# A change to a kernel

A Trainium2 kernel in raw Bass. Each change is traced through the code before it is run; then its result is given, and at the end why.

## The inputs

From the reference program:

~~~python
kernel_name = 'mk_metaformer_d1_conv_nchw512_r4_1ee51f'
~~~

The reference program's inputs, by name, type and shape:

~~~text
x: float32 [16, 128, 16, 16]
L0_conv_w_pw1: float32 [256, 128]
L0_conv_w_pw2: float32 [128, 256]
L0_conv_star_scale: float32 [1]
L0_conv_star_bias: float32 [1]
L0_conv_rw_fc1_w: float32 [64, 128, 1, 1]
L0_conv_rw_fc1_b: float32 [64]
L0_conv_rw_conv_w: float32 [64, 64, 1, 1]
L0_conv_rw_conv_b: float32 [64]
L0_conv_rw_fc2_w: float32 [1024, 64, 1, 1]
L0_conv_rw_fc2_b: float32 [1024]
L0_conv_sp_fc1_w: float32 [64, 128, 3, 3]
L0_conv_sp_fc1_b: float32 [64]
L0_conv_sp_fc2_w: float32 [1024, 64, 3, 3]
L0_conv_sp_fc2_b: float32 [1024]
L0_conv_complex_weights: float32 [16, 9, 4, 2]
L0_conv_spatial_weights: float32 [16, 16, 4]
L0_ffn_gate_w: float32 [8, 128]
L0_ffn_w1: float32 [8, 384, 128]
L0_ffn_w3: float32 [8, 384, 128]
L0_ffn_w2: float32 [8, 128, 384]
~~~

## The kernel

This version passes the check below. Parts that the changes do not touch are left out, as marked.

~~~python
from contextlib import ExitStack
import numpy as np
import concourse.bass as bass
from concourse import mybir
ALU = mybir.AluOpType
ACT = mybir.ActivationFunctionType
AX = mybir.AxisListType
F32 = mybir.dt.float32
F32R = mybir.dt.float32r
I32 = mybir.dt.int32
U32 = mybir.dt.uint32
F16 = mybir.dt.float16
ds = bass.ds
P = 128
DIM = 128
MED = 2 * DIM
NF = 4
SIZE = 16
FS = SIZE // 2 + 1
PIX = SIZE * SIZE
BATCH = 16
PAIRS = BATCH // 2
HALF = 64
TAPS = 9
PAD = SIZE + 2
NTOK = BATCH * PIX
TILES = NTOK // P
E = 8
HID = 384
HC = HID // P
SLOT_TILES = 2 * TILES + E
BUFS = 8
AHEAD = 5
X_CHUNKS = (0, 4, 12, 20, TILES)
GROUPS = 4
GCOLS = 2 * TILES // GROUPS
LN_C_EPS = 1e-6
LN_T_EPS = 1e-5
def fourier_tables():
# ... lines 40 to 44 left out
    def at(ky, kx):
        return (ky % SIZE) * FS + kx
    for par in range(2):
# ... lines 48 to 52 left out
        for n, (ky, kx) in enumerate(full):
# ... lines 54 to 59 left out
            if kx in (0, 8):
                terms = [(at(ky, kx), 0.5, 0.5), (at(-ky, kx), 0.5, -0.5)]
            else:
                terms = [(at(ky, kx), 1.0, 1.0)]
            for b, cr, ci in terms:
# ... lines 65 to 68 left out
        for n, (ky, kx) in enumerate(real):
            row = (len(full) + n) if n < 2 else (64 + len(full) + n - 2)
            cs = np.cos((2 * np.pi / SIZE) * (ky * h + kx * w)).ravel()
            forward[par, :, row] = cs
            inverse[par, row] = cs / PIX
            sel[0, 0, at(ky, kx), par, row] = 1.0
    inverse = np.concatenate([inverse, inverse * np.array([1.0, -1.0])[:, None, None]], axis=2)
    sel = sel.transpose(2, 0, 1, 3, 4).reshape(SIZE * FS, 2, 4, P)
    return (forward.transpose(1, 0, 2).astype(np.float32), inverse.transpose(1, 0, 2).astype(np.float32),
            np.ascontiguousarray(sel.astype(np.float32)))
def wait_done(eng, sem, count):
    if isinstance(count, int) and count <= 0:
        return
    eng.wait_ge(sem, count)
def wait_apart(eng, sem, count):
    if not isinstance(count, int):
        count = eng.to_reg(count)
        eng.wait_ge(sem, 1)
    wait_done(eng, sem, count)
def pair_loop(eng, step):
    step(0, 0)
    step(1, 1)
    with eng.Fori(1, PAIRS // 2 - 1) as n:
        for u in range(2):
            step(n * 2 + u, u)
    step(PAIRS - 2, 0)
    step(PAIRS - 1, 1)
def filter_loop(eng, step):
    for i in range(3):
        step(i, i % 2)
    with eng.Fori(1, PAIRS // 2 - 1) as n:
        for k in range(2):
            step(n * 2 + 1 + k, 1 - k)
    step(PAIRS - 1, 1)
def tile_loop(eng, step):
    for b in range(BUFS):
        step(b, b)
    with eng.Fori(1, SLOT_TILES // BUFS - 1) as n:
        for b in range(BUFS):
            step(n * BUFS + b, b)
    for b in range(BUFS):
        step(SLOT_TILES - BUFS + b, b)
def first(i):
    return isinstance(i, int) and i == 0
def last(i, n):
    return isinstance(i, int) and i == n - 1
def deferred(i):
    return isinstance(i, int) and i >= PAIRS - 2
def flat(ap):
    return ap.rearrange("p a n -> p (a n)")
def metaformer(nc, io):
    with ExitStack() as ctx:
        def sb(name, shape, dt=F32):
            return ctx.enter_context(nc.sbuf_tensor(name, shape, dt))
        tn_dram = nc.dram_tensor("tn_dram", (NTOK, DIM), F32).ap()
        y_dram = nc.dram_tensor("y_dram", (2 * NTOK + SLOT_TILES * P, DIM), F32).ap()
# ... lines 125 to 148 left out
        T = sb("T", [P, TILES, DIM])
        mix = sb("mix", [P, 2, TILES])
        idx_gather = sb("idx_gather", [P, SLOT_TILES], U32)
        idx_scatter = sb("idx_scatter", [P, SLOT_TILES], U32)
        tile_experts = sb("tile_experts", [1, SLOT_TILES // BUFS], I32)
        logits = sb("logits", [P, TILES, E])
        st6 = sb("st6", [P, 2, 4, 6])
# ... lines 156 to 164 left out
        rows = sb("rows", [P, 3, PAIRS, SIZE])
        tap_sum = sb("tap_sum", [P, 3, 3, PAIRS])
        tap_k = sb("tap_k", [P, 5, P])
        rw_k = sb("rw_k", [P, P])
        lg = sb("lg", [P, 2, NF, 2, BATCH])
        lmax = sb("lmax", [P, 2, 32])
        lsum = sb("lsum", [P, 2, 32])
        r_hl = sb("r_hl", [P, 2, 2, P], F32R)
        RS = sb("RS", [P, 2, 2, PAIRS, P], F32R)
        q_i32 = sb("q_i32", [P, 2 * TILES], I32)
        q_i32b = sb("q_i32b", [P, 2 * TILES], I32)
        q_e32 = sb("q_e32", [P, E], I32)
        spec = sb("spec", [P, 2, PAIRS, 512])
        shared = sb("shared", [P, 7680])
        rw2 = sb("rw2", [P, NF * MED])
        idx_g = [sb(f"idx_g{u}", [P, 4], U32) for u in range(2)]
        idx_s = [sb(f"idx_s{u}", [P, 4], U32) for u in range(2)]
        with nc.sbuf_tensor("star", [P, 2, PAIRS, 512], F32) as star, nc.sbuf_tensor("buf", [P, 8, 512], F32) as buf:
            pass
        w_lo = sb("w_lo", [P, 8192], F32R)
        w3_hi = sb("w3_hi", [P, E * HID], F32R)
        xgt_hl = sb("xgt_hl", [P, 2, 2, P], F32R)
        relu_x, sq_x = buf[:, 0:2, :], buf[:, 2:4, :]
        fold = [[buf[:, 4 + 2 * u + e, :] for e in range(2)] for u in range(2)]
        vt_c = [[buf[:, 2 * u + m, :] for m in range(2)] for u in range(2)]
        tnt = [buf[:, 4, :], buf[:, 5, :]]
        sp2 = shared[:, 0:5 * NF * MED].rearrange("p (t n) -> p t n", t=5)
        sel, sel_b = spec[:, 0, PAIRS - 2:PAIRS, :], spec[0:SIZE * FS - P, 1, PAIRS - 2:PAIRS, :]
        def area(tensor, first_col):
            at = [first_col]
            def take(n):
                a = tensor[:, at[0]:at[0] + n]
                at[0] += n
                assert at[0] <= tensor.shape[1]
                return a
            return take
# ... lines 201 to 231 left out
        ff = area(shared[:, :], 0)
        xg, yo = ([ff(P) for _ in range(BUFS)] for _ in range(2))
        xgt = [[xgt_hl[:, u, h] for h in range(2)] for u in range(2)]
        silu, hid, hidt = ([ff(HID), ff(HID)] for _ in range(3))
        w1_hl = (RS[:].rearrange("p c g b m -> p (c g b m)")[:, 0:E * HID], w_lo[:, 0:E * HID])
        w3_hl = (w3_hi[:, :], w_lo[:, E * HID:2 * E * HID])
        cc = area(star_area, 0)
        ya, yb = ([cc(512) for _ in range(4)] for _ in range(2))
        bank = [ctx.enter_context(nc.psum_tensor(f"bank{n}", [P, 512], F32)) for n in range(8)]
        ps_tr, ps_r, ps_pw, ps_x, ps_conv = bank[0], bank[1], bank[2:4], bank[4:6], bank[6:8]
        ps_w, ps_v, ps_y = bank[0:3], (bank[3:5], bank[5:7]), bank[7]
        ps_tot, ps_rank, ps_idx = bank[0], bank[1], bank[2]
        p_x, p_y, p_h1, p_h3, p_ht = bank[0], bank[1], bank[2:4], bank[4:6], bank[6:8]
        S = {n: ctx.enter_context(nc.semaphore(n)) for n in (
            "ident_in consts_in tab_in x_in0 x_in1 x_in2 x_in3 route_in w1_in w3_in w2_in w_hi w_lo pad_zero coef_zero mhalf_set coef_ps "
            "coef_hi coef_lo coef_in a_stats a_aggr a_eps a_rstd a_norm a_tr a_xc a_xp a_pw a_conv a_rw1 a_relu_s "
            "a_relu_r a_rw2 a_rsum a_rows a_relu a_sq a_star a_fold a_dft a_spec r_cols r_full r_taps r_mm "
            "r_log r_max r_sub r_exp r_sum r_rec r_norm r_tr r_hi r_lo r_rows b_w b_sw b_p b_cross b_u b_y "
            "b_vt b_vts b_w2 b_t b_stats b_aggr b_eps b_rstd b_norm b_tn0 b_tn1 b_tr b_tnt "
            "b_gate b_logit q_iota q_tri q_dve q_ready q_exp_done q_count q_ranks q_oh_tile q_oh_ready q_oh_used q_idx_done "
            "q_tables g_idx s_idx f_tr f_xh f_xt f_h f_silu f_act f_ht f_hts f_y f_ys "
            "c_in0 c_in1 c_in2 c_in3 rs_zero k_zero w_zero r_cat c_sum c_done out_sent").split()}
        S.update({f"{n}{b}": ctx.enter_context(nc.semaphore(f"{n}{b}")) for n in ("g_x", "y_out") for b in range(BUFS)})
        def star_at(j, i):
            return flat(star[:, j, ds(i, 1), :])
        def spec_at(lo, hi, e, i):
            return flat(spec[lo:hi, e, ds(i, 1), :])
        def tokens(i):
            return T[:, ds(i * 4, 4), :]
        def routing_rows(eng, kind):
            eng.wait_ge(S["r_hi"], 1)
            eng.wait_ge(S["r_lo"], 1)
            eng.wait_ge(S["rs_zero"], 1)
            for r in range(4):
                row = 16 * (1 - kind) + 4 * r
                eng.dma_start(RS[row:row + 4].rearrange("f c g b m -> f (c g b) m").bitcast(F32),
                              r_hl[:, r % 2, kind, :].bitcast(F32)).then_inc(S["r_rows"], 16)
        CONSTS = 16 * 14
        block = ctx.enter_context(nc.Block())
        @block.sync
        def _(sp):
            x_tiles = io["x"].rearrange("(t p) c -> p t c", p=P)
            consts = ((), ((wp1, "wp1"), (sp1, "sp1")), ((fwd, "fwd"),), ())
            for c in range(4):
                for dst, name in consts[c]:
                    sp.dma_start(dst[:], io[name]).then_inc(S["consts_in"], 16)
                t = X_CHUNKS[c]
                sp.dma_start(T[:, t:X_CHUNKS[c + 1], :], x_tiles[:, t:X_CHUNKS[c + 1], :]).then_inc(S[f"x_in{c}"], 16)
            for dst, name in ((inv, "inv"), (wp2, "wp2"), (route_b, "route_b"),
                              (sw_rows, "sw_rows"), (cw_a, "cw_a"), (cw_b, "cw_b")):
                sp.dma_start(dst[:], io[name]).then_inc(S["tab_in"], 16)
            sp.wait_ge(S["w_zero"], 3)
            sp.dma_start(gate[:, 0:E], io["gate"]).then_inc(S["tab_in"], 16)
            sp.dma_start(sel, io["sel_a"]).then_inc(S["tab_in"], 16)
            sp.dma_start(sel_b, io["sel_b"]).then_inc(S["tab_in"], 16)
            sp.dma_start(sp2[0:HALF, 0:5], io["sp2_even"]).then_inc(S["route_in"], 16)
            sp.dma_start(sp2[HALF:P, 0:4], io["sp2_odd"]).then_inc(S["route_in"], 16)
            for g in range(2):
                sp.dma_start(rw2[HALF * g:HALF * g + HALF], io["rw2"]).then_inc(S["route_in"], 16)
            sp.wait_ge(S["coef_zero"], 1)
            sp.wait_ge(S["coef_hi"], 2)
            sp.wait_ge(S["coef_lo"], 2)
            for r in range(4):
                sp.dma_start(coef[4 * r:4 * r + 4, 0:4, :].bitcast(F32), coef_hl[:, r // 2, 0:4 * P].rearrange(
                    "f (c k) -> f c k", c=4).bitcast(F32)).then_inc(S["coef_in"], 16)
                sp.dma_start(coef[16 + 4 * r:20 + 4 * r, 4:6, :].bitcast(F32), coef_hl[:, r // 2, 4 * P:4 * P + PIX].rearrange(
                    "f (c k) -> f c k", c=2).bitcast(F32)).then_inc(S["coef_in"], 16)
            routing_rows(sp, 0)
            def store_tn(i, u):
                sp.wait_ge(S["b_norm"], i + 1)
                sp.dma_start(tn_dram[ds(i * (4 * P), 4 * P), :].rearrange("(q p) d -> p q d", p=P),
                             xn[:, u, :, :]).then_inc(S[f"b_tn{u}"], 16)
            pair_loop(sp, store_tn)
            sp.wait_ge(S["b_u"], 2 * PAIRS)
            sp.dma_start(w1s, io["w1"]).then_inc(S["w1_in"], 16)
            sp.dma_start(w3s, io["w3"]).then_inc(S["w3_in"], 16)
            sp.wait_ge(S["b_cross"], 2 * PAIRS)
            sp.dma_start(w2s, io["w2"]).then_inc(S["w2_in"], 16)
            for b in range(BUFS):
                sp.wait_ge(S[f"y_out{b}"], 16 * (SLOT_TILES // BUFS))
            y_tok = y_dram[0:2 * NTOK, :].rearrange("(k t p) d -> k p t d", k=2, p=P)
            for i in range(PAIRS):
                u = i % 4
                wait_done(sp, S["c_done"], i - 3)
                sp.dma_start(ya[u].rearrange("p (t d) -> p t d", t=4), y_tok[0, :, 4 * i:4 * i + 4, :])\
                    .then_inc(S[f"c_in{u}"], 16)
                sp.dma_start(yb[u].rearrange("p (t d) -> p t d", t=4), y_tok[1, :, 4 * i:4 * i + 4, :])\
                    .then_inc(S[f"c_in{u}"], 16)
        @block.gpsimd
        def _(pool):
# ... lines 322 to 330 left out
            pool.affine_select(out=tri[:, :], in_=tri[:, :], compare_op=ALU.is_gt, fill=0.0, base=0,
                               pattern=[[1, P]], channel_multiplier=-1).then_inc(S["q_tri"], 1)
            pool.memset(RS[:].rearrange("p c g b m -> p (c g b m)").bitcast(F32), 0.0).then_inc(S["rs_zero"], 1)
            pool.memset(tap_k[:].rearrange("p t b -> p (t b)"), 0.0).then_inc(S["k_zero"], 1)
            pool.memset(rw_k[:, :], 0.0).then_inc(S["k_zero"], 1)
            pool.wait_ge(S["mhalf_set"], 1)
            def inv_std(aggr, added, done, eps, i, u):
                wait_apart(pool, S[aggr], i + 1)
                pool.tensor_scalar(var_eps[:, u, :], mv[:, u, :, 1], eps, None, ALU.add).then_inc(S[added], 1)
                wait_apart(pool, S[added], i + 1)
                pool.tensor_tensor(rstd[:, u, :], var_eps[:, u, :], mhalf[:, :], ALU.pow).then_inc(S[done], 1)
            def border(i, u):
                wait_apart(pool, S["a_xc"], i + 1)
                wait_done(pool, S["a_conv"], i - 1)
                pool.tensor_copy(xp[:, u, :, 1:SIZE + 1, 1:SIZE + 1],
                                 xc[:, u, :].rearrange("p (g a b) -> p g a b", g=2, a=SIZE)).then_inc(S["a_xp"], 1)
            def fold_rows(i, u):
                pool.wait_ge(S["a_star"], i * 2 + 2)
                wait_done(pool, S["a_dft"], i * 2 - 2)
                pool.tensor_tensor(fold[u][0], star_at(0, i), star_at(1, i), ALU.add).then_inc(S["a_fold"], 1)
                pool.tensor_tensor(fold[u][1], star_at(0, i), star_at(1, i), ALU.subtract)\
                    .then_inc(S["a_fold"], 1)
            def phase_a(i, u):
                if not last(i, PAIRS):
                    inv_std("a_aggr", "a_eps", "a_rstd", LN_C_EPS, i + 1, 1 - u)
                if not deferred(i):
                    fold_rows(i, u)
                if not last(i, PAIRS):
                    border(i + 1, 1 - u)
            inv_std("a_aggr", "a_eps", "a_rstd", LN_C_EPS, 0, 0)
            pool.wait_ge(S["pad_zero"], 1)
            border(0, 0)
            pair_loop(pool, phase_a)
            fold_rows(PAIRS - 2, 0)
            fold_rows(PAIRS - 1, 1)
            pool.wait_ge(S["a_conv"], PAIRS)
            pool.wait_ge(S["r_taps"], 2)
            for ap, pat, base, cm in (
                    (q_rev.rearrange("p (t e) -> p t e", e=E), [[0, TILES], [-1, E]], E, 0),
                    (id_row, [[P, GCOLS]], 1, 1),
                    (slot_row, [[1, P], [0, GCOLS]], 0, 0),
                    (tile_row, [[1, SLOT_TILES], [0, GCOLS]], 0, 0),
                    (q_offset.rearrange("p (g j) -> p g j", g=GROUPS), [[GCOLS * P, GROUPS], [0, SLOT_TILES]], 0, 0),
                    (q_trash, [[P, SLOT_TILES]], 2 * NTOK + 1, 1),
                    (q_jtok.rearrange("p (e j) -> p e j", e=E), [[0, E], [P, SLOT_TILES]], 0, 0)):
                pool.iota(ap, pat, base=base, channel_multiplier=cm,
                          allow_small_or_imprecise_dtypes=True).then_inc(S["q_iota"], 1)
            pool.memset(q_one, 1.0).then_inc(S["q_iota"], 1)
            for b in range(BUFS):
                pool.memset(q_power[:, b::BUFS], float(E ** b)).then_inc(S["q_iota"], 1)
            def spatial(i, u):
                for j in range(2):
                    pool.wait_ge(S["b_sw"], i * 2 + j + 1)
                    wait_done(pool, S["b_vt"], i * 2 - 2)
                    pool.tensor_tensor(u_c[u][j], star_at(j, i), sw_c[j], ALU.mult).then_inc(S["b_u"], 1)
            def spectral(i, u):
                for e in range(2):
                    pool.wait_ge(S["b_cross"], i * 2 + e + 1)
                    wait_done(pool, S["b_vt"], i * 2 - 2)
                    pool.tensor_tensor(y_c[u][e], prod[e], cross[e], ALU.add).then_inc(S["b_y"], 1)
            def phase_b(i, u):
                if not last(i, PAIRS):
                    spatial(i + 1, 1 - u)
                if not first(i):
                    inv_std("b_aggr", "b_eps", "b_rstd", LN_T_EPS, i - 1, 1 - u)
                if not last(i, PAIRS):
                    spectral(i + 1, 1 - u)
            spatial(0, 0)
            spectral(0, 0)
            filter_loop(pool, phase_b)
            inv_std("b_aggr", "b_eps", "b_rstd", LN_T_EPS, PAIRS - 1, 1)
            for n, (w, hl) in enumerate(((w1s, w1_hl), (w3s, w3_hl))):
                pool.wait_ge(S["w_hi"], n + 1)
                pool.tensor_tensor(hl[1], w, hl[0].bitcast(F32), ALU.subtract).then_inc(S["w_lo"], 1)
            pool.wait_ge(S["q_tables"], 1)
            for u in range(2):
                pool.wait_ge(S[f"b_tn{u}"], 16 * (PAIRS // 2))
            def gather(j, b):
                quad, col = b // 4, b % 4
                wait_apart(pool, S["f_tr"], j - BUFS + 1 if col else j - 4)
                if col == 0:
                    pool.tensor_copy(idx_g[quad][:, :], idx_gather[:, ds(j, 4)]).then_inc(S["g_idx"], 4)
                    wait_apart(pool, S["g_idx"], j + 4)
                pool.indirect_dma_start(xg[b], None, tn_dram, bass.IndirectOffsetOnAxis(
                    ap=idx_g[quad][:, col:col + 1], axis=0)).then_inc(S[f"g_x{b}"], 16)
            def scatter(j, b):
                wait_apart(pool, S["f_ys"], j + 1)
                quad, col = b // 4, b % 4
                if col == 0:
                    pool.tensor_copy(idx_s[quad][:, :], idx_scatter[:, ds(j, 4)]).then_inc(S["s_idx"], 4)
                    wait_apart(pool, S["s_idx"], j + 4)
                pool.indirect_dma_start(y_dram, bass.IndirectOffsetOnAxis(ap=idx_s[quad][:, col:col + 1], axis=0),
                                        yo[b], None).then_inc(S[f"y_out{b}"], 16)
            for b in range(AHEAD):
                gather(b, b)
            def step(j, b):
                if not isinstance(j, int) or j + AHEAD < SLOT_TILES:
                    gather(j + AHEAD, (b + AHEAD) % BUFS)
                if not isinstance(j, int) or j >= 2:
                    scatter(j - 2, (b - 2) % BUFS)
            tile_loop(pool, step)
            scatter(SLOT_TILES - 2, BUFS - 2)
            scatter(SLOT_TILES - 1, BUFS - 1)
        @block.scalar
        def _(act):
            act.dma_start(ident[:, :], io["ident"]).then_inc(S["ident_in"], 16)
            act.dma_start(rw1[:, :], io["rw1"]).then_inc(S["consts_in"], 16)
# ... lines 438 to 446 left out
            def image(i, u):
                act.wait_ge(S["a_tr"], i + 1)
                wait_done(act, S["a_rw1"], i - 1)
                wait_done(act, S["a_xp"], i - 1)
                act.activation(xc[:, u, :], ps_tr[:, :], ACT.Copy).then_inc(S["a_xc"], 1)
            def star_relu(i):
                for j in range(2):
                    act.wait_ge(S["a_pw"], i * 2 + j + 1)
                    wait_done(act, S["a_sq"], i * 2 + j - 1)
                    act.activation(relu_x[:, j, :], ps_pw[j][:, :], ACT.Relu).then_inc(S["a_relu"], 1)
            def star_square(i):
                for j in range(2):
                    act.wait_ge(S["a_relu"], i * 2 + j + 1)
                    wait_done(act, S["a_star"], i * 2 + j - 1)
                    act.activation(sq_x[:, j, :], relu_x[:, j, :], ACT.Square).then_inc(S["a_sq"], 1)
            def phase_a(i, u):
# ... lines 463 to 465 left out
                act.wait_ge(S["a_conv"], i + 1)
                act.activation(s_all[:, ds(i, 1), :, :].rearrange("p o a b -> p (o a b)"), ps_conv[u][:, 0:PIX],
                               ACT.Relu, bias=sp1_b[:, 0:1]).then_inc(S["a_relu_s"], 1)
                act.wait_ge(S["a_rw1"], i + 1)
# ... lines 470 to 473 left out
                act.activation(r2[:, :], ps_r[:, 0:PIX], ACT.Relu, bias=rwc_b[:, 0:1],
                               accum_out=rsum[:, ds(i, 1)]).then_inc(S["a_rsum"], 1)
            image(0, 0)
            act.wait_ge(S["consts_in"], CONSTS)
            pair_loop(act, phase_a)
            star_relu(PAIRS - 2)
            star_square(PAIRS - 2)
            act.wait_ge(S["coef_ps"], 1)
            act.activation(coef_hl[:, 0, 0:4 * P], ps_x[0][0:NF, :], ACT.Copy).then_inc(S["coef_hi"], 1)
            act.activation(coef_hl[:, 0, 4 * P:4 * P + PIX], sw_rows[:, :], ACT.Copy).then_inc(S["coef_hi"], 1)
            act.wait_ge(S["r_sub"], 1)
            lg_flat = lg[:].rearrange("p s f c b -> p (s f c b)")
            act.activation(lg_flat, lg_flat, ACT.Exp).then_inc(S["r_exp"], 1)
            star_relu(PAIRS - 1)
            act.wait_ge(S["r_tr"], 1)
            act.activation(r_hl[:, 0, :, :].rearrange("p s m -> p (s m)"), ps_tr[:, 0:2 * P], ACT.Copy)\
                .then_inc(S["r_hi"], 1)
            routing_rows(act, 1)
            star_square(PAIRS - 1)
            def spatial(i):
                for j in range(2):
                    act.wait_ge(S["b_w"], i * 6 + j + 1)
                    wait_done(act, S["b_u"], i * 2 + j - 1)
                    act.activation(sw_c[j], ps_w[j][:, :], ACT.Copy).then_inc(S["b_sw"], 1)
            def branch_copy(i, u, m):
                act.wait_ge(S["b_vt"], i * 2 + m + 1)
                wait_done(act, S["b_w2"], i - 1)
                act.activation(vt_c[u][m], ps_v[u][m][:, :], ACT.Copy).then_inc(S["b_vts"], 1)
            def gate_copy(i, u):
                act.wait_ge(S["b_tr"], i + 1)
                wait_done(act, S["b_gate"], i - 1)
                act.activation(tnt[u], ps_v[1 - u][0][:, :], ACT.Copy).then_inc(S["b_tnt"], 1)
            def phase_b(i, u):
                if not last(i, PAIRS):
                    spatial(i + 1)
                branch_copy(i, u, 0)
                if not isinstance(i, int) or i >= 2:
                    gate_copy(i - 2, u)
                branch_copy(i, u, 1)
# ... lines 513 to 518 left out
            for n, (w_in, w, hl) in enumerate((("w1_in", w1s, w1_hl), ("w3_in", w3s, w3_hl))):
                act.wait_ge(S[w_in], 16)
                if n == 0:
                    act.wait_ge(S["b_w"], 6 * PAIRS)
                else:
                    act.wait_ge(S["b_gate"], PAIRS)
                act.activation(hl[0], w, ACT.Copy).then_inc(S["w_hi"], 1)
            def x_high(j, u):
                act.wait_ge(S["f_tr"], j + 1)
                wait_done(act, S["f_h"], j - 1)
                act.activation(xgt[u][0], p_x[:, 0:P], ACT.Copy).then_inc(S["f_xh"], 1)
            def hidden_copy(j, u):
                act.wait_ge(S["f_ht"], j + 1)
                wait_done(act, S["f_y"], j - 1)
                act.activation(hidt[u], p_ht[u][:, 0:HID], ACT.Copy).then_inc(S["f_hts"], 1)
            def step(j, u):
                if not last(j, SLOT_TILES):
                    x_high(j + 1, 1 - u)
                act.wait_ge(S["f_h"], j + 1)
                wait_done(act, S["f_act"], j - 1)
                act.activation(silu[u], p_h1[u][:, 0:HID], ACT.Silu).then_inc(S["f_silu"], 1)
                if not first(j):
                    hidden_copy(j - 1, 1 - u)
# ... lines 542 to 550 left out
        def _(pe):
            pe.wait_ge(S["ident_in"], 16)
            def transposes(i, u):
                pe.wait_ge(S["a_norm"], i + 1)
                wait_done(pe, S["a_xc"], i)
                for t in range(4):
                    mm = pe.transpose(ps_tr[:, t * P:(t + 1) * P], xn[:, u, t, :], ident[:, :])
                mm.then_inc(S["a_tr"], 1)
            def star_matmul(i, u):
                pe.wait_ge(S["a_xc"], i + 1)
                for j in range(2):
                    wait_done(pe, S["a_relu"], i * 2 + j - 1)
                    for g in range(2):
                        mm = pe.matmul(ps_pw[j][:, g * MED:(g + 1) * MED],
                                       xc[:, u, (2 * g + j) * P:(2 * g + j + 1) * P], wp1[:, :], start=True, stop=True)
                    mm.then_inc(S["a_pw"], 1)
            def forward(i, u):
                for e in range(2):
                    pe.wait_ge(S["a_fold"], i * 2 + e + 1)
                    wait_done(pe, S["a_spec"], i * 2 + e - 1)
                    pe.matmul(ps_x[e][:, :], fwd[:, e, :], fold[u][e], start=True, stop=True).then_inc(S["a_dft"], 1)
# ... lines 572 to 612 left out
                block_k = slice(k % 4 * P, (k % 4 + 1) * P)
                for t in range(5):
                    pe.matmul(ps_conv[k // 4][:, block_k], sp2[:, t, k * P:(k + 1) * P], tap_k[:, t, :],
                              start=(t == 0), stop=(t == 4))
                mm = pe.matmul(bank[k // 4][:, block_k], rw2[:, k * P:(k + 1) * P], rw_k[:, :], start=True, stop=True)
            mm.then_inc(S["r_mm"], 1)
            star_matmul(PAIRS - 1, 1)
            pe.wait_ge(S["coef_lo"], 2)
            forward(PAIRS - 2, 0)
            pe.wait_ge(S["r_norm"], 1)
            for s in range(2):
                mm = pe.transpose(ps_tr[:, s * P:(s + 1) * P], lg[:, s].rearrange("p f c b -> p (f c b)"),
                                  ident[:, :])
            mm.then_inc(S["r_tr"], 1)
            pe.wait_ge(S["coef_in"], 16 * 8)
            pe.wait_ge(S["r_rows"], 16 * 8)
            pe.wait_ge(S["a_relu"], 2 * PAIRS)
            ring = (4, 5, 0, 2, 1, 3)
            def filters(i, order):
                free = ((("b_cross", i * 2 - 1),), (("b_p", i * 2),), (("b_cross", i * 2),),
                        (("b_sw", i * 2 + 1),), (("b_sw", i * 2 + 2),), (("b_p", i * 2 + 1),))
                for n in order:
                    for name, count in free[n]:
                        wait_done(pe, S[name], count)
                    pe.matmul(ps_w[n % 3][:, :], coef[:, ring[n], :],
                              RS[:, :, :, ds(i, 1), :].rearrange("r c g b m -> r g c (b m)"), start=True, stop=True)\
                        .then_inc(S["b_w"], 1)
            def branch(i, u, m):
                pe.wait_ge(S["b_u"], i * 2 + 2)
                if not isinstance(i, int) or i >= 3:
                    if m == 0:
                        pe.wait_ge(S["b_tnt"], i - 2)
                    else:
                        pe.wait_ge(S["b_logit"], i - 2)
                wait_done(pe, S["b_vts"], i * 2 - 3 + m)
                for g in range(2):
                    for j in range(2):
                        pe.matmul(ps_v[u][m][:, (2 * g + j) * P:(2 * g + j + 1) * P],
                                  u_c[u][j][:, g * MED + m * P:g * MED + (m + 1) * P], ident[:, :],
                                  start=(g == 0 and j == 0), stop=False, is_transpose=True)
                pe.wait_ge(S["b_y"], i * 2 + 2)
                for e in range(2):
                    for g in range(2):
                        mm = pe.matmul(ps_v[u][m][:, g * PIX:(g + 1) * PIX],
                                       y_c[u][e][:, g * MED + m * P:g * MED + (m + 1) * P], inv[:, e, :],
                                       start=False, stop=(e == 1 and g == 1))
                mm.then_inc(S["b_vt"], 1)
            def project(i, u):
                pe.wait_ge(S["b_vts"], i * 2 + 2)
                wait_done(pe, S["b_t"], i)
                for t in range(4):
                    for m in range(2):
                        mm = pe.matmul(ps_y[:, t * P:(t + 1) * P], vt_c[u][m][:, t * P:(t + 1) * P], wp2[:, m, :],
                                       start=(m == 0), stop=(m == 1))
                mm.then_inc(S["b_w2"], 1)
            def turn_tokens(i, u):
                pe.wait_ge(S["b_norm"], i + 1)
                wait_done(pe, S["b_vts"], min(2 * PAIRS, i * 2 + 4) if isinstance(i, int) else i * 2 + 4)
                for t in range(4):
                    mm = pe.transpose(ps_v[1 - u][0][:, t * P:(t + 1) * P], xn[:, u, t, :], ident[:, :])
                mm.then_inc(S["b_tr"], 1)
            def gating(i, u):
                pe.wait_ge(S["b_tnt"], i + 1)
                for t in range(4):
                    mm = pe.matmul(ps_v[1 - u][1][:, t * P:(t + 1) * P], tnt[u][:, t * P:(t + 1) * P], gate[:, :],
                                   start=True, stop=True)
                mm.then_inc(S["b_gate"], 1)
            def phase_b(i, u):
                lagging = not isinstance(i, int) or i >= 2
                if not last(i, PAIRS):
                    filters(i + 1, (0, 1, 2))
# ... lines 684 to 717 left out
            pe.wait_ge(S["w2_in"], 16)
            pe.wait_ge(S["q_tables"], 1)
            def transpose_x(j, b):
                pe.wait_ge(S[f"g_x{b}"], (j - b) * (16 // BUFS) + 16)
                wait_done(pe, S["f_xt"], j)
                pe.transpose(p_x[:, 0:P], xg[b], ident[:, :]).then_inc(S["f_tr"], 1)
            def turn(j, u):
                pe.wait_ge(S["f_act"], j + 1)
                wait_done(pe, S["f_hts"], j - 1)
                for c in range(HC):
                    mm = pe.transpose(p_ht[u][:, c * P:(c + 1) * P], hid[u][:, c * P:(c + 1) * P], ident[:, :])
                mm.then_inc(S["f_ht"], 1)
            def experts_of(n):
                word = pe.value_load(tile_experts[0:1, ds(n, 1)], min_val=0, max_val=E ** BUFS - 1)
                return [(word // E ** k) % E for k in range(BUFS)]
            def down(j, u, e):
                pe.wait_ge(S["f_hts"], j + 1)
                wait_done(pe, S["f_ys"], j)
                for c in range(HC):
                    mm = pe.matmul(p_y[:, 0:DIM], hidt[u][:, c * P:(c + 1) * P], w2s[:, c, ds(e * DIM, DIM)],
                                   start=(c == 0), stop=(c == HC - 1))
                mm.then_inc(S["f_y"], 1)
            def step(j, b):
                u = b % 2
                if not last(j, SLOT_TILES):
                    transpose_x(j + 1, (b + 1) % BUFS)
                if b == 0:
                    n = j // BUFS
                    before[:] = experts_of(n - 1)[-2:] if not first(j) else []
                    held[:] = experts_of(n)
                cols = ds(held[b] * HID, HID)
                pe.wait_ge(S["f_xt"], j + 1)
                wait_done(pe, S["f_act"], j - 1)
# ... lines 751 to 754 left out
                if not first(j):
                    turn(j - 1, 1 - u)
                if not isinstance(j, int) or j >= 2:
                    down(j - 2, u, held[b - 2] if b >= 2 else before[b])
            held, before = [], []
            transpose_x(0, 0)
# ... lines 761 to 765 left out
        def _(dve):
            def stats(ph, i, u):
                for t in range(4):
                    op = dve.bn_stats(st6[:, u, t, :], flat(T[:, ds(i * 4 + t, 1), :]))
                op.then_inc(S[ph + "_stats"], 1)
                wait_apart(dve, S[ph + "_stats"], i + 1)
                for t in range(4):
                    op = dve.bn_aggr(mv[:, u, t, :], st6[:, u, t, :])
                op.then_inc(S[ph + "_aggr"], 1)
            def normalise(ph, i, u):
                dve.wait_ge(S[ph + "_rstd"], i + 1)
                for t in range(4):
                    op = dve.tensor_scalar(xn[:, u, t, :], flat(T[:, ds(i * 4 + t, 1), :]), mv[:, u, t, 0:1],
                                           rstd[:, u, t:t + 1], ALU.subtract, ALU.mult)
                op.then_inc(S[ph + "_norm"], 1)
            def star_scale(i):
                for j in range(2):
                    dve.wait_ge(S["a_sq"], i * 2 + j + 1)
                    dve.tensor_scalar(star_at(j, i), sq_x[:, j, :], star_s[:, 0:1], star_b[:, 0:1], ALU.mult, ALU.add)\
                        .then_inc(S["a_star"], 1)
            def spectrum_copy(i):
                for e in range(2):
                    dve.wait_ge(S["a_dft"], i * 2 + e + 1)
                    dve.tensor_copy(spec_at(0, P, e, i), ps_x[e][:, :]).then_inc(S["a_spec"], 1)
            def phase_a(i, u):
                if isinstance(i, int) and i < 2:
                    for c in ((1,), (2, 3))[i]:
                        dve.wait_ge(S[f"x_in{c}"], 16)
# ... lines 794 to 837 left out
            for s, banks in ((0, ps_conv), (1, bank[0:2])):
                for h in range(2):
                    dve.scalar_tensor_tensor(
                        out=lg[:, s].rearrange("p f c b -> p (f c) b")[:, 4 * h:4 * h + 4],
                        in0=banks[h][:, :].rearrange("p (k n) -> p k n", k=4)[:, :, 0:BATCH], scalar=1.0 / PIX,
                        in1=route_b[:, 8 * s + 4 * h:8 * s + 4 * h + 4].unsqueeze(2).to_broadcast([P, 4, BATCH]),
                        op0=ALU.mult, op1=ALU.add).then_inc(S["r_log"], 1)
            lg_f = lg[:].rearrange("p s f c b -> p s f (c b)")
            dve.wait_ge(S["r_log"], 4)
            dve.tensor_reduce(lmax[:, :, :], lg_f.rearrange("p s f r -> p s r f"), AX.X, ALU.max)\
                .then_inc(S["r_max"], 1)
            dve.wait_ge(S["r_max"], 1)
            dve.tensor_tensor(lg_f, lg_f, lmax[:, :, :].unsqueeze(2).to_broadcast([P, 2, NF, 32]), ALU.subtract)\
                .then_inc(S["r_sub"], 1)
            dve.wait_ge(S["r_exp"], 1)
            dve.tensor_reduce(lsum[:, :, :], lg_f.rearrange("p s f r -> p s r f"), AX.X, ALU.add)\
                .then_inc(S["r_sum"], 1)
            dve.wait_ge(S["r_sum"], 1)
            dve.reciprocal(lmax[:, :, :], lsum[:, :, :]).then_inc(S["r_rec"], 1)
            dve.wait_ge(S["r_rec"], 1)
            dve.tensor_tensor(lg_f, lg_f, lmax[:, :, :].unsqueeze(2).to_broadcast([P, 2, NF, 32]), ALU.mult)\
                .then_inc(S["r_norm"], 1)
            spectrum_copy(PAIRS - 2)
            dve.wait_ge(S["r_hi"], 1)
            dve.tensor_tensor(r_hl[:, 1, :, :].rearrange("p s m -> p (s m)"), ps_tr[:, 0:2 * P],
                              r_hl[:, 0, :, :].rearrange("p s m -> p (s m)").bitcast(F32), ALU.subtract)\
                .then_inc(S["r_lo"], 1)
            star_scale(PAIRS - 1)
            spectrum_copy(PAIRS - 1)
            def filter_products(i, e):
                n_p, n_s = (2, 3) if e == 0 else (4, 5)
                dve.wait_ge(S["b_w"], i * 6 + n_p + 1)
                wait_done(dve, S["b_y"], i * 2 + e - 1)
                dve.tensor_tensor(prod[e], spec_at(0, P, e, i), ps_w[n_p % 3][:, :], ALU.mult)\
                    .then_inc(S["b_p"], 1)
                dve.wait_ge(S["b_w"], i * 6 + n_s + 1)
                dve.tensor_tensor(cross[e][0:64], spec_at(64, P, e, i), ps_w[n_s % 3][0:64, :], ALU.mult)
                dve.tensor_tensor(cross[e][64:P], spec_at(0, 64, e, i), ps_w[n_s % 3][64:P, :], ALU.mult)\
                    .then_inc(S["b_cross"], 1)
            def residual(i, u):
                dve.wait_ge(S["b_w2"], i + 1)
                dve.tensor_tensor(tokens(i), tokens(i), ps_y[:, :].rearrange("p (t d) -> p t d", t=4), ALU.add)\
                    .then_inc(S["b_t"], 1)
                wait_apart(dve, S["b_t"], i + 1)
                stats("b", i, u)
            def normalise_tokens(i, u):
                wait_done(dve, S[f"b_tn{u}"], i * 8 - 8 * u)
                wait_done(dve, S["b_tr"], i - 1)
                normalise("b", i, u)
            def logit_copy(i, u):
                dve.wait_ge(S["b_gate"], i + 1)
                dve.tensor_copy(logits[:, ds(i * 4, 4), :],
                                ps_v[1 - u][1][:, :].rearrange("p (t e) -> p t e", t=4)[:, :, 0:E])\
                    .then_inc(S["b_logit"], 1)
            def phase_b(i, u):
                if not last(i, PAIRS):
                    filter_products(i + 1, 0)
                if not first(i):
                    residual(i - 1, 1 - u)
                if not last(i, PAIRS):
                    filter_products(i + 1, 1)
                if not first(i):
                    normalise_tokens(i - 1, 1 - u)
                if not isinstance(i, int) or i >= 2:
                    logit_copy(i - 2, u)
            filter_products(0, 0)
# ... lines 904 to 907 left out
            for i in range(PAIRS - 2, PAIRS):
                logit_copy(i, i % 2)
            done = [0]
            def then(op):
                done[0] += 1
                op.then_inc(S["q_dve"], 1)
                dve.wait_ge(S["q_dve"], done[0])
            def by_tile(a):
                return a.rearrange("p (t e) -> p t e", e=E)
            def over_experts(a):
                return a.unsqueeze(2).to_broadcast([P, TILES, E])
            dve.wait_ge(S["b_logit"], PAIRS)
            dve.wait_ge(S["q_iota"], 8 + BUFS)
            source = logits[:, :, :]
            for k in range(2):
# ... lines 923 to 977 left out
            then(dve.scalar_tensor_tensor(out=q_digit[0:1, :], in0=q_inv[0:1, :], scalar=float(E - 1),
                                          in1=q_power[0:1, :], op0=ALU.min, op1=ALU.mult))
            then(dve.tensor_reduce(q_v[0:1, 0:SLOT_TILES // BUFS], q_digit[0:1, :].rearrange("p (n b) -> p n b", b=BUFS),
                                   AX.X, ALU.add))
            then(dve.tensor_copy(tile_experts[0:1, :], q_v[0:1, 0:SLOT_TILES // BUFS]))
            dve.wait_ge(S["q_oh_used"], GROUPS)
            by_group = ps_idx[:, 0:GROUPS * SLOT_TILES]
            then(dve.scalar_tensor_tensor(out=q_ids, in0=by_group, scalar=0.0, in1=q_offset, op0=ALU.is_gt, op1=ALU.mult))
            then(dve.tensor_tensor(q_ids, q_ids, by_group, ALU.add))
            then(dve.tensor_reduce(q_v, q_ids.rearrange("p (g j) -> p j g", g=GROUPS), AX.X, ALU.add))
            then(dve.tensor_scalar(q_inv, q_v, 0.0, None, ALU.is_equal))
            then(dve.tensor_tensor(q_inv, q_inv, q_trash, ALU.mult))
            then(dve.tensor_tensor(q_v, q_v, q_inv, ALU.add))
            then(dve.tensor_scalar(idx_scatter[:, :], q_v, -1.0, None, ALU.add))
            dve.tensor_scalar(idx_gather[:, :], idx_scatter[:, :], NTOK - 1, None, ALU.bitwise_and)\
                .then_inc(S["q_tables"], 1)
            def x_low(j, u):
                dve.wait_ge(S["f_xh"], j + 1)
                wait_done(dve, S["f_h"], j - 1)
                dve.tensor_tensor(xgt[u][1], p_x[:, 0:P], xgt[u][0].bitcast(F32), ALU.subtract).then_inc(S["f_xt"], 1)
            def y_copy(j, b):
                dve.wait_ge(S["f_y"], j + 1)
                wait_done(dve, S[f"y_out{b}"], (j - b) * (16 // BUFS))
                dve.tensor_copy(yo[b], p_y[:, 0:DIM]).then_inc(S["f_ys"], 1)
            def step(j, b):
                u = b % 2
                if not last(j, SLOT_TILES):
                    x_low(j + 1, 1 - u)
                if not isinstance(j, int) or j >= 3:
                    y_copy(j - 3, (b - 3) % BUFS)
                dve.wait_ge(S["f_silu"], j + 1)
                wait_done(dve, S["f_ht"], j - 1)
                dve.tensor_tensor(hid[u], silu[u], p_h3[u][:, 0:HID], ALU.mult).then_inc(S["f_act"], 1)
            x_low(0, 0)
            tile_loop(dve, step)
            for j in range(SLOT_TILES - 3, SLOT_TILES):
                y_copy(j, j % BUFS)
            for i in range(PAIRS):
                u = i % 4
                dve.wait_ge(S[f"c_in{u}"], 32 * (i // 4 + 1))
                for k, y in enumerate((ya[u], yb[u])):
                    for t in range(4):
                        tile = T[:, 4 * i + t, :]
                        op = dve.scalar_tensor_tensor(out=tile, in0=y[:, t * DIM:(t + 1) * DIM],
                                                      scalar=mix[:, k, 4 * i + t:4 * i + t + 1], in1=tile,
                                                      op0=ALU.mult, op1=ALU.add)
                    if k == 0:
                        op.then_inc(S["c_sum"], 1)
                        dve.wait_ge(S["c_sum"], i + 1)
# ... lines 1027 to 1059 left out
def kernel(**inputs):
    import concourse.bacc as bacc
    from concourse.bass_utils import run_bass_kernel_spmd
    arrays = layouts(**{k: np.asarray(a) for k, a in inputs.items()})
    nc = bacc.Bacc("TRN2", target_bir_lowering=False, num_devices=1)
    io = {k: nc.dram_tensor(f"in_{k}", a.shape, mybir.dt.from_np(a.dtype), kind="ExternalInput").ap()
          for k, a in arrays.items()}
    io["out"] = nc.dram_tensor("out", (NTOK, DIM), F32, kind="ExternalOutput").ap()
    metaformer(nc, io)
    r = run_bass_kernel_spmd(nc, [{f"in_{k}": a for k, a in arrays.items()}], core_ids=[0])
    out = r.results[0]["out"]
    return np.ascontiguousarray(out.reshape(BATCH, SIZE, SIZE, DIM).transpose(0, 3, 1, 2))
~~~

## The check

Each version is built for the chip and then run in the instruction-level simulator with its race detector on. The run must end, and the outputs must be finite and agree with the reference within bounds. A version can fail by a data race, a semaphore race, a deadlock, NaN or inf, wrong values, a read of memory that it has not written, or a refusal by the build. The simulator fills memory that was never written with NaN and refuses most reads of bytes that still belong to an earlier tile. The race detector takes semaphore waits and drains, with what follows from them, as order. Queue order serves between TensorE's matmuls and transposes, except in the row-tile case below; on another engine it does not order a compute instruction's write after an earlier compute instruction's read, whatever the distance. It also counts as data races, when nothing orders them, two engines on one PSUM bank and 32-partition quadrant, reads included; two matmuls from different row tiles of one tiling mode into one bank and quadrant; and two Pool instructions in which different Q7 cores both read or both write the same 16 partitions, the cores being counted from each operand's start partition. A wait on an engine's compute instruction covers its earlier compute instructions. Most reads of SBUF or PSUM bytes last written under another tensor's name are refused, padding included.

## Change 1, to the kernel above

~~~diff
--- before.py
+++ after.py
@@ -177,8 +177,8 @@
         spec = sb("spec", [P, 2, PAIRS, 512])
         shared = sb("shared", [P, 7680])
         rw2 = sb("rw2", [P, NF * MED])
-        idx_g = [sb(f"idx_g{u}", [P, 4], U32) for u in range(2)]
-        idx_s = [sb(f"idx_s{u}", [P, 4], U32) for u in range(2)]
+        idx_g = sb("idx_g", [P, BUFS], U32)
+        idx_s = sb("idx_s", [P, BUFS], U32)
         with nc.sbuf_tensor("star", [P, 2, PAIRS, 512], F32) as star, nc.sbuf_tensor("buf", [P, 8, 512], F32) as buf:
             pass
         w_lo = sb("w_lo", [P, 8192], F32R)
@@ -246,7 +246,7 @@
             "ident_in consts_in tab_in x_in0 x_in1 x_in2 x_in3 route_in w1_in w3_in w2_in w_hi w_lo pad_zero coef_zero mhalf_set coef_ps "
             "coef_hi coef_lo coef_in a_stats a_aggr a_eps a_rstd a_norm a_tr a_xc a_xp a_pw a_conv a_rw1 a_relu_s "
             "a_relu_r a_rw2 a_rsum a_rows a_relu a_sq a_star a_fold a_dft a_spec r_cols r_full r_taps r_mm "
-            "r_log r_max r_sub r_exp r_sum r_rec r_norm r_tr r_hi r_lo r_rows b_w b_sw b_p b_cross b_u b_y "
+            "r_log r_max r_sub r_exp r_sum r_rec r_norm r_tr r_hi r_lo r_rows r_rows_pool b_w b_sw b_p b_cross b_u b_y "
             "b_vt b_vts b_w2 b_t b_stats b_aggr b_eps b_rstd b_norm b_tn0 b_tn1 b_tr b_tnt "
             "b_gate b_logit q_iota q_tri q_dve q_ready q_exp_done q_count q_ranks q_oh_tile q_oh_ready q_oh_used q_idx_done "
             "q_tables g_idx s_idx f_tr f_xh f_xt f_h f_silu f_act f_ht f_hts f_y f_ys "
@@ -258,14 +258,13 @@
             return flat(spec[lo:hi, e, ds(i, 1), :])
         def tokens(i):
             return T[:, ds(i * 4, 4), :]
-        def routing_rows(eng, kind):
+        def routing_rows(eng, blocks, done):
             eng.wait_ge(S["r_hi"], 1)
             eng.wait_ge(S["r_lo"], 1)
             eng.wait_ge(S["rs_zero"], 1)
-            for r in range(4):
-                row = 16 * (1 - kind) + 4 * r
-                eng.dma_start(RS[row:row + 4].rearrange("f c g b m -> f (c g b) m").bitcast(F32),
-                              r_hl[:, r % 2, kind, :].bitcast(F32)).then_inc(S["r_rows"], 16)
+            for r in blocks:
+                eng.dma_start(RS[4 * r:4 * r + 4].rearrange("f c g b m -> f (c g b) m").bitcast(F32),
+                              r_hl[:, r % 2, 1 - r // 4, :].bitcast(F32)).then_inc(S[done], 16)
         CONSTS = 16 * 14
         block = ctx.enter_context(nc.Block())
         @block.sync
@@ -296,7 +295,7 @@
                     "f (c k) -> f c k", c=4).bitcast(F32)).then_inc(S["coef_in"], 16)
                 sp.dma_start(coef[16 + 4 * r:20 + 4 * r, 4:6, :].bitcast(F32), coef_hl[:, r // 2, 4 * P:4 * P + PIX].rearrange(
                     "f (c k) -> f c k", c=2).bitcast(F32)).then_inc(S["coef_in"], 16)
-            routing_rows(sp, 0)
+            routing_rows(sp, range(5), "r_rows")
             def store_tn(i, u):
                 sp.wait_ge(S["b_norm"], i + 1)
                 sp.dma_start(tn_dram[ds(i * (4 * P), 4 * P), :].rearrange("(q p) d -> p q d", p=P),
@@ -362,7 +361,6 @@
             border(0, 0)
             pair_loop(pool, phase_a)
             fold_rows(PAIRS - 2, 0)
-            fold_rows(PAIRS - 1, 1)
             pool.wait_ge(S["a_conv"], PAIRS)
             pool.wait_ge(S["r_taps"], 2)
             for ap, pat, base, cm in (
@@ -378,6 +376,8 @@
             pool.memset(q_one, 1.0).then_inc(S["q_iota"], 1)
             for b in range(BUFS):
                 pool.memset(q_power[:, b::BUFS], float(E ** b)).then_inc(S["q_iota"], 1)
+            routing_rows(pool, range(5, 8), "r_rows_pool")
+            fold_rows(PAIRS - 1, 1)
             def spatial(i, u):
                 for j in range(2):
                     pool.wait_ge(S["b_sw"], i * 2 + j + 1)
@@ -406,20 +406,18 @@
             for u in range(2):
                 pool.wait_ge(S[f"b_tn{u}"], 16 * (PAIRS // 2))
             def gather(j, b):
-                quad, col = b // 4, b % 4
-                wait_apart(pool, S["f_tr"], j - BUFS + 1 if col else j - 4)
-                if col == 0:
-                    pool.tensor_copy(idx_g[quad][:, :], idx_gather[:, ds(j, 4)]).then_inc(S["g_idx"], 4)
-                    wait_apart(pool, S["g_idx"], j + 4)
+                wait_apart(pool, S["f_tr"], j - BUFS + 1)
+                if b == 0:
+                    pool.tensor_copy(idx_g[:, :], idx_gather[:, ds(j, BUFS)]).then_inc(S["g_idx"], BUFS)
+                    wait_apart(pool, S["g_idx"], j + BUFS)
                 pool.indirect_dma_start(xg[b], None, tn_dram, bass.IndirectOffsetOnAxis(
-                    ap=idx_g[quad][:, col:col + 1], axis=0)).then_inc(S[f"g_x{b}"], 16)
+                    ap=idx_g[:, b:b + 1], axis=0)).then_inc(S[f"g_x{b}"], 16)
             def scatter(j, b):
                 wait_apart(pool, S["f_ys"], j + 1)
-                quad, col = b // 4, b % 4
-                if col == 0:
-                    pool.tensor_copy(idx_s[quad][:, :], idx_scatter[:, ds(j, 4)]).then_inc(S["s_idx"], 4)
-                    wait_apart(pool, S["s_idx"], j + 4)
-                pool.indirect_dma_start(y_dram, bass.IndirectOffsetOnAxis(ap=idx_s[quad][:, col:col + 1], axis=0),
+                if b == 0:
+                    pool.tensor_copy(idx_s[:, :], idx_scatter[:, ds(j, BUFS)]).then_inc(S["s_idx"], BUFS)
+                    wait_apart(pool, S["s_idx"], j + BUFS)
+                pool.indirect_dma_start(y_dram, bass.IndirectOffsetOnAxis(ap=idx_s[:, b:b + 1], axis=0),
                                         yo[b], None).then_inc(S[f"y_out{b}"], 16)
             for b in range(AHEAD):
                 gather(b, b)
@@ -488,7 +486,6 @@
             act.wait_ge(S["r_tr"], 1)
             act.activation(r_hl[:, 0, :, :].rearrange("p s m -> p (s m)"), ps_tr[:, 0:2 * P], ACT.Copy)\
                 .then_inc(S["r_hi"], 1)
-            routing_rows(act, 1)
             star_square(PAIRS - 1)
             def spatial(i):
                 for j in range(2):
@@ -625,7 +622,8 @@
                                   ident[:, :])
             mm.then_inc(S["r_tr"], 1)
             pe.wait_ge(S["coef_in"], 16 * 8)
-            pe.wait_ge(S["r_rows"], 16 * 8)
+            pe.wait_ge(S["r_rows"], 16 * 5)
+            pe.wait_ge(S["r_rows_pool"], 16 * 3)
             pe.wait_ge(S["a_relu"], 2 * PAIRS)
             ring = (4, 5, 0, 2, 1, 3)
             def filters(i, order):
~~~

### Trace

1. The diff, in order.
   - `idx_g` and `idx_s` change from two [P, 4] tensors each to one [P, 8] tensor each.
   - One semaphore is added, `r_rows_pool`.
   - `routing_rows` takes a range of 4-row blocks and a semaphore name.
   - SP issues blocks 0 to 4 of RS on `r_rows`.
   - Pool issues `fold_rows(7)` after the iotas and memsets. In front of it stand blocks 5 to 7 on `r_rows_pool`.
   - `gather` waits `f_tr >= j-7` everywhere and copies 8 indices at b == 0. `scatter` copies 8 indices at b == 0.
   - ACT loses `routing_rows(act, 1)`.
   - PE waits `r_rows >= 80` and `r_rows_pool >= 48`.

2. RS mapping. The old kind 0 wrote rows 16+4r and kind 1 wrote rows 4r, both from `r_hl[:, r % 2, kind]`. Now block r writes row 4r with kind `1 - r // 4`. Blocks 0 to 3 take kind 1 at rows 0 to 12, and blocks 4 to 7 take kind 0 at rows 16 to 28. The parity is kept, because 4 is even. All eight blocks are covered once, and 5·16 = 80 and 3·16 = 48 match the waits. Both sides are bitcast to F32, so there is no cast. This closes.

3. Does the Pool issue make a cycle? Pool waits for `r_hi`, `r_lo` and `rs_zero` before `fold_rows(7)`. `r_hi` needs `r_tr`, which needs `star_matmul(7)`, `forward(6)` and `r_norm`. `forward(6)` needs `a_fold` 14, given by `fold_rows(6)`, which is still issued earlier. ACT reaches `r_hi` after `star_relu(7)`, whose `a_sq` and `a_pw` inputs do not need fold 7. DVE reaches `r_lo` after `spectrum_copy(6)`, which needs only `forward(6)`. `forward(7)` does not appear before the PE row waits in the printed lines. No printed link leads from these to fold 7, so there is no cycle.

4. What did ACT's removed waits carry? They were `r_hi`, `r_lo` and `rs_zero`. The next ACT work is `star_square(7)`, guarded by `a_relu` and `a_star`. `spatial(0)` waits `b_w >= 1`, and PE issues that matmul only after both row semaphores, hence after `r_lo`. ACT therefore does not touch bank 0 while DVE subtracts from `ps_tr`.

5. Do the iotas, now ahead of fold 7, overwrite anything it reads? Fold 7 reads star pair 7 and writes buf 6 and 7. The q areas are defined in left-out lines. The iotas never waited on `a_dft` of pair 7, so the printed waits indicate no sharing with fold[1]. Star is still read by `spatial` throughout phase b. Nothing printed gives a fault.

6. Bounds of the index copies. Gathers with b == 0 are at j = 0, 8, ..., 64. SLOT_TILES is 64 + 8 = 72, so `ds(64, 8)` ends at 72. Scatter has the same range. `g_idx` reaches j + 8 after each copy, which equals each wait, so the counts match. All 8 columns are written before use.

7. xg slot reuse: gather j overwrites `xg[b]`, read by transpose j-8. `f_tr >= j-7` covers it.

8. Index tensor reuse in `gather`. The copy at j = 8 overwrites columns that gathers 0 to 7 used. Its wait is `f_tr >= 1`, which proves only gather 0. The old copy waited `f_tr >= j-4` = 4, proving gathers 0 to 3, exactly the users of that quad. Is there other cover? Step 2 runs `gather(7, 7)` and then `scatter(0, 0)`, which copies `idx_s` and waits `s_idx >= 8`. That wait covers earlier Pool instructions, gather 7's issue among them. Step 3 then does the copy. If the index read counts as Pool's own, the s_idx wait closes this; if it belongs to the DMA until completion, gathers 1 to 7 are open. The same holds at j = 16: gather 15 in step 10, `scatter(8)` with its wait in step 10, the copy in step 11.

9. Index tensor reuse in `scatter`. At step 10 Pool runs `gather(15, 7)`, then `scatter(8, 0)`: wait `f_ys >= 9`, then `pool.tensor_copy(idx_s[:, :], ...)`. Scatter 7, issued at step 9, reads `idx_s[:, 7:8]`. What orders that read before the write?
   - The last `s_idx` wait was at step 2 and the last `g_idx` wait at step 3, in `gather(8)`. Both precede scatters 1 to 7.
   - `f_ys >= 9` means y_copy(8), which waited `y_out0 >= 16`: scatter 0 only.
   - DVE ran `x_low(12)` before y_copy(8), so transpose 12 and gather 12 are done. Gather 12 was issued in step 7 ahead of scatter 5. Even if its completion counted for everything Pool issued earlier, it reaches only scatter 4.
   - `gather(15)` waits `f_tr >= 8`, which is gather 7.
   
   Scatters 5, 6 and 7 have no cover. `y_out7` is waited on by y_copy(15), much later.

10. Did the old scatter have cover? The old copy at j = 8 wrote `idx_s[0]`, used by scatters 0 to 3. The copy at j = 4 in step 6, with its `s_idx >= 8` wait, came after scatter 3 in step 5 and before step 10. The gather 12 chain reaches scatter 4 too. The second tensor gave that distance, and the merged one removes it.

11. Could Pool's queue serve as the order? The check says queue order off TensorE does not order a write after an earlier read, whatever the distance. The Trainium skill's GPSIMD engine reference says consecutive Pool instructions are not a barrier between Q7 cores. Its DMA page says Q7 cores build the SWDGE descriptors, so index bytes of partitions owned by other cores may be read while those cores already run the copy. Adjacent issue gives no order, and the hazard recurs at j = 16, 24, ..., 64.

12. Semaphore growth is one name on the list. The SBUF bytes of the index tensors are unchanged: two of 16 bytes become one of 32, twice.

13. Weighing. The routing split, counts and bounds hold. The unclosed place is the `idx_s` copy at j = 8 against the index reads of scatters 5 to 7, with the `idx_g` copy also open if the reads are held to DMA completion. It depends on no rare schedule, since the ordering is simply missing. The remaining doubt is whether the detector tracks the offset read of an indirect DMA. The forecast is a data race on the index tensor.

Verdict before the run: it fails with a data race (chance of passing: 29 in 100).

### Result

The version failed with a data race.

~~~text
RaceCondition: Single-core race (core 0)
WRITE(idx_g) without proper synchronization with prior op READ(idx_g) that updates g_x5 to 16, but this WRITE only waited on g_x5 >= 0.
Prior Instruction I-495 :  PL DMACopy out=[dt.float32@shared_set+640:[[7680, 128], [1, 128]]] in=[dt.float32@tn_dram_set:[[128, 4096], [1, 128]], dt.uint32@idx_g_set+5:[[8, 128], [1, 1]], R[Pool_last_index_493]] queue=qPoolDynamic mode=Copy oob_is_err=True cce_op=AluOpType.bypass single_packet=False ant_dge_precooked=False  update:S[g_x5]+=16
Current Instruction I-509 :  PL TensorCopy out=[dt.uint32@idx_g_set:[[8, 128], [1, 8]]] in=[dt.uint32@idx_gather_set+8:[[72, 128], [1, 8]]]  update:S[g_idx]+=8
~~~

## Trying a fix

Step 8 found this fault: `gather(8, 0)` rewrites all of `idx_g`, while gather 5's offset read belongs to its DMA until `g_x5` reaches 16, and `f_tr >= 1` does not cover that. Step 9 names the same slip in `idx_s`. Each refill needs the previous round's eight DMA completions.

~~~diff
--- before.py
+++ after.py
@@ -406,7 +406,16 @@
             for u in range(2):
                 pool.wait_ge(S[f"b_tn{u}"], 16 * (PAIRS // 2))
+            def round_done(name, count):
+                dynamic = not isinstance(count, int)
+                if dynamic:
+                    count = pool.to_reg(count)
+                for k in range(BUFS):
+                    if dynamic:
+                        pool.wait_ge(S[f"{name}{k}"], 1)
+                    wait_done(pool, S[f"{name}{k}"], count)
             def gather(j, b):
                 wait_apart(pool, S["f_tr"], j - BUFS + 1)
                 if b == 0:
+                    round_done("g_x", j * (16 // BUFS))
                     pool.tensor_copy(idx_g[:, :], idx_gather[:, ds(j, BUFS)]).then_inc(S["g_idx"], BUFS)
                     wait_apart(pool, S["g_idx"], j + BUFS)
@@ -416,4 +425,5 @@
                 wait_apart(pool, S["f_ys"], j + 1)
                 if b == 0:
+                    round_done("y_out", j * (16 // BUFS))
                     pool.tensor_copy(idx_s[:, :], idx_scatter[:, ds(j, BUFS)]).then_inc(S["s_idx"], BUFS)
                     wait_apart(pool, S["s_idx"], j + BUFS)
~~~

At a refill for tile j every slot has had j/8 DMAs, so each `g_x` or `y_out` semaphore ends at 2j, the count now awaited; j = 0 skips it. All these DMAs are already issued and need nothing later from Pool, so no cycle arises. Later increments on the slots follow the wait. The risk is one register serving eight waits inside the loop, or a fault in the routing split that only shows in the values. Chance of passing: 85 in 100.

The patched version failed with a semaphore race.

~~~text
SemaphoreRace: Pool (I-613) waits for semaphore $227 y_out5 >= 1, which can be met part-way through Pool (I-557) (incremented it to 16): on hardware the wait may pass before all of it has landed.
~~~

### A second try, on top of the first

The run shows no `idx_g` race any more; a slip of the first patch stops it. The helper `round_done` copied the preliminary `wait_ge(..., 1)` from `wait_apart`. That suits engine semaphores, which count by 1 or by whole copies, but `y_out5` is raised by a DMA in steps up to 16. The first round inside the loop is `scatter(8, 0)` with count 8·2 = 16, and scatter 5, the message's I-557 by its "incremented it to 16", may then still be in flight. A value of 1 says nothing of its landing. The `g_x` waits share that preliminary count. A repair can make it a whole DMA: every dynamic call has j >= 8, so 16 is always reached, and never exceeds the real count 2j that follows. Changing it in `round_done` mends both names.

~~~diff
--- before.py
+++ after.py
@@ -412,5 +412,5 @@
                 for k in range(BUFS):
                     if dynamic:
-                        pool.wait_ge(S[f"{name}{k}"], 1)
+                        pool.wait_ge(S[f"{name}{k}"], 16)
                     wait_done(pool, S[f"{name}{k}"], count)
             def gather(j, b):
~~~

Sixteen can only be met by a slot's whole first DMA. In later rounds a slot's second DMA raises the same semaphore, but it is ordered after the first: gather 13 follows `f_tr >= 6`, and scatter 13 follows y_copy(13), which waits `y_out5 >= 16`. The register wait for 2j stays and closes both index races. What could remain is a fault at the end of the run or wrong values from the routing split, which no message has shown. Chance of passing: 86 in 100.

The patched version passed the check.

The last run confirms both refill guards and the count of 16 in a version that passes; it was not run on a chip. The patch cures the fault: each refill waits until the earlier round has landed. Of the eight completions that the refill in `gather(8, 0)` needs, those on `g_x0` to `g_x4` were already covered; only those on `g_x5` to `g_x7` were still open. No run tested either guard alone.

## Why change 1 failed

The deciding rule is read from the first message: an indirect DMA holds its index read until a wait covers its completion, and the `s_idx` wait after gather 7 does not. `f_ys >= 1` covers gathers 0 to 4, since `x_low(4)` precedes `y_copy(0)`. Before the change, `f_tr >= 4` covered all users of `idx_g[0]`. A second rule showed: only full multiples of 16 prove that DMAs landed, as the Trainium skill's DMA page states.

The trace in hindsight. Step 8 found the reported pair, but step 13 ranked `idx_s` first, so the cause was only partly placed.

Step 8 is false in "gathers 1 to 7 are open": the `f_ys >= 1` wait reaches `g_x4`, leaving 5 to 7. Its open question is settled: the `s_idx` wait does not cover the index read. That also removes the `s_idx >= 8` cover offered in step 10; the gather 12 chain likely remains. Step 13 is wrong to call `idx_s` "The unclosed place" and leave `idx_g` conditional: the message names `idx_g`.

The `idx_s` race of step 9 was not run to a report; the patched version closes it with the `y_out` waits. Steps 3 and 5 leaned on left-out lines.

To carry over. When index tensors of indirect DMAs are merged or widened, list every DMA that still uses the overwritten columns and check that each one's index read is covered before the copy, for example by a wait on its semaphore for the full count that the DMA reaches, a multiple of 16, or through a chain. In this checker a wait on a later Pool compute instruction did not stand in for that.
